# A change to a kernel

A Trainium2 kernel in raw Bass. Each change is traced through the code before it is run; then its result is given, and at the end why.

## The inputs

From the reference program:

~~~python
kernel_name = 'mk_adaln_ffn_d1_seqx_r8_3a8685'
~~~

The reference program's inputs, by name, type and shape:

~~~text
x: float32 [32, 32, 512]
itok_B_0_23: int32 [32]
L0_cond_W: float32 [512, 512]
L0_cond_b: float32 [512]
L0_cond_lora_As: float32 [32, 512, 16]
L0_cond_lora_Bs: float32 [32, 16, 512]
L0_ffn_router_w: float32 [512, 16]
L0_ffn_router_b: float32 [16]
L0_ffn_router_bias: float32 [16]
L0_ffn_ew1: float32 [16, 512, 128]
L0_ffn_eb1: float32 [16, 128]
L0_ffn_ew2: float32 [16, 512, 128]
L0_ffn_eb2: float32 [16, 128]
L0_ffn_ew3: float32 [16, 128, 512]
L0_ffn_eb3: float32 [16, 512]
L0_ffn_sw1: float32 [512, 256]
L0_ffn_sb1: float32 [256]
L0_ffn_sw2: float32 [512, 256]
L0_ffn_sb2: float32 [256]
L0_ffn_sw3: float32 [256, 512]
L0_ffn_sb3: float32 [512]
~~~

## The kernel

This version passes the check below. Parts that the changes do not touch are left out, as marked.

~~~python
from contextlib import ExitStack
import concourse.bass as bass
from concourse import mybir
# ... lines 4 to 9 stand in the diff
P = 128
SEQS, SEQ_LEN, DIM = 32, 32, 512
T = SEQS * SEQ_LEN
TILES = T // P
KC = DIM // P
SLOTS, RANK = 32, 16
LORA_SCALE = 32 / RANK
SEQ_PER_GROUP = P // RANK
GROUPS_L = SEQS * RANK // P
# ... lines 19 to 24 stand in the diff
W12 = KC * 2 * INTER
IC = SHARED // P
HALF = T // 2
XCHUNKS = GROUPS_L + 1
WARM_UP = 16
SHARED_OUT = TILES - 1
BIG = 3.0e38
UNROLL = 4
XT_RING = 4
EXPERTS_PER_LOAD = 4
ARENA_KIB = 180
LOOP_END = BLOCKS - BLOCKS % UNROLL
# ... lines 37 to 42 stand in the diff
    xt_rows = nc.dram_tensor("xt_rows", (T, DIM), F32, kind="Internal").ap()
    y_rows = nc.dram_tensor("y_rows", (K * T + BLOCKS * P, DIM), F32, kind="Internal").ap()
    with ExitStack() as ctx:
        def sb(name, shape, dt=F32):
            return ctx.enter_context(nc.sbuf_tensor(name, shape, dt))
        def sem(name):
            return ctx.enter_context(nc.semaphore(name))
        bank = [ctx.enter_context(nc.psum_tensor(f"bank{i}", [P, 512], F32)) for i in range(8)]
# ... lines 51 to 54 left out
        rb_sb = sb("rb_sb", [P, E])
        rbias_sb = sb("rbias_sb", [P, E])
        sb12_sb = sb("sb12_sb", [P, 2, IC])
# ... lines 58 to 66 left out
        yg_sb = at(0, "yg_sb", [P, TILES, K, DIM])
# ... lines 68 to 75 left out
        x_sb = at(112, "x_sb", [P, TILES, DIM])
# ... lines 77 to 83 left out
        sw3_raw = at(144, "sw3_raw", [P, IC, DIM])
        sw3_split = at(148, "sw3_h", [P, IC, DIM], F32R), at(144, "sw3_l", [P, IC, DIM], F32R)
# ... lines 86 to 89 left out
        onehot_off = at(152, "onehot_off", [P, K * TILES, P], F32R)
        hsT_sb = at(160, "hsT_sb", [P, IC, T])
        hsT_split = at(152, "hsT_h", [P, IC, T], F32R), at(160, "hsT_l", [P, IC, T], F32R)
        blk_tok = at(168, "blk_tok", [P, K * TILES, BPAD], F32R)
        blk_hit = at(172, "blk_hit", [P, K * TILES, BPAD])
        selpos = at(170, "selpos", [P, K, TILES, E])
        xg_sb = at(168, "xg_sb", [P, 4, DIM])
# ... lines 97 to 115 stand in the diff
        lora_row = sb("lora_row", [P, GROUPS_L], I32)
        lg = sb("lg", [P, TILES, E])
        lgs = sb("lgs", [P, TILES, E])
# ... lines 119 to 139 stand in the diff
        eid_f = sb("eid_f", [1, BPAD])
        top_f = sb("top_f", [1, 1])
        nused = sb("nused", [1, 1], I32)
        ngroups = sb("ngroups", [1, 1], I32)
        nused_even = sb("nused_even", [1, 1], I32)
        even16 = sb("even16", [1, 1])
# ... lines 146 to 157 stand in the diff
        slot_no = sb("slot_no", [P, BPAD])
        seq_in, small_in, x_in, b12_in, sw3_in = (
            sem("seq_in"), sem("small_in"), sem("x_in"), sem("b12_in"), sem("sw3_in"))
        condW_in = [sem(f"condW_in{k}") for k in range(KC)]
        xT_in = [sem(f"xT_in{c}") for c in range(XCHUNKS)]
        sw12_in, experts_in = sem("sw12_in"), sem("experts_in")
        lora_in = [sem(f"lora_in{g}") for g in range(GROUPS_L)]
        condW_hi, condW_done, rw_hi, rw_done = sem("condW_hi"), sem("condW_done"), sem("rw_hi"), sem("rw_done")
        xT_hi, xT_done, sw12_hi, sw12_done = sem("xT_hi"), sem("xT_done"), sem("sw12_hi"), sem("sw12_done")
        loraA_hi, loraA_done, loraB_hi, loraB_done = (
            sem("loraA_hi"), sem("loraA_done"), sem("loraB_hi"), sem("loraB_done"))
        lhT_hi, lhT_done, xtT_hi, xtT_done = sem("lhT_hi"), sem("lhT_done"), sem("xtT_hi"), sem("xtT_done")
        pool_step, consts_ready, consts_f = sem("pool_step"), sem("consts_ready"), sem("consts_f")
        lora_row_ready = sem("lora_row_ready")
        loraA_turned, lh_done, lh_masked = sem("loraA_turned"), sem("lh_done"), sem("lh_masked")
# ... lines 173 to 180 stand in the diff
            sem("left_ready"), sem("blk_hit_ready"), sem("blk_tok_ready"), sem("slot_row_ready"))
        slot_tok_ready, eid_ready, gate_ready, gateT_done, gateT_copied = (
            sem("slot_tok_ready"), sem("eid_ready"), sem("gate_ready"), sem("gateT_done"), sem("gateT_copied"))
        sh_gate_done, sh_up_done, sh_silu, sh_hidden = (
            sem("sh_gate_done"), sem("sh_up_done"), sem("sh_silu"), sem("sh_hidden"))
        gathered = [sem(f"gathered{s}") for s in range(4)]
        xg_turned, xgT_copied, a_done, pre_ready, act_ready, h_ready = (
            sem("xg_turned"), sem("xgT_copied"), sem("a_done"), sem("pre_ready"), sem("act_ready"), sem("h_ready"))
        h_turned, hT_copied, y_done, y_copied = sem("h_turned"), sem("hT_copied"), sem("y_done"), sem("y_copied")
        y_scattered = [sem(f"y_scattered{s}") for s in range(2)]
        shared_done, acc_shared, y_in = sem("shared_done"), sem("acc_shared"), [sem(f"y_in{i}") for i in range(TILES)]
        acc_done, out_stored = sem("acc_done"), sem("out_stored")
        def xt_place(i):
            return xt_ring[i % XT_RING // 2][:, i % 2, :]
# ... lines 195 to 201 stand in the diff
            return eng.value_load(eid[0:1, LOOP_AT:LOOP_AT + 1], min_val=FULL - UNROLL, max_val=LOOP_END - UNROLL)
        def blocks_left(eng):
            return eng.value_load(eid[0:1, LEFT_AT:LEFT_AT + 1], min_val=0, max_val=DRAINED)
        def each_group(eng, first, top, group):
# ... lines 206 to 221 left out
        def xT_chunk(c):
            return (0, slice(c * P, (c + 1) * P)) if c < 2 else (c - 1, slice(0, GT))
# ... lines 224 to 226 left out
        def _(sp):
# ... lines 228 to 242 left out
            sp.dma_start(rb_sb[:], router_b.partition_broadcast(P)).then_inc(small_in, 16)
            sp.dma_start(rbias_sb[:], router_bias.partition_broadcast(P)).then_inc(small_in, 16)
# ... lines 245 to 260 left out
            sp.wait_ge(sh_up_done, IC)
            sp.dma_start(b12_sb[:], b12.partition_broadcast(P)).then_inc(b12_in, 16)
            sp.wait_ge(sh_up_done, 2 * IC)
            for i in range(TILES):
                sp.wait_ge(y_copied, UNROLL + i)
                sp.dma_start(x_sb[:, i, :], x[i * P:(i + 1) * P, :]).then_inc(x_in, 16)
            sp.wait_ge(slot_row_ready, 1)
            even = sp.value_load(eid[0:1, EVEN_AT:EVEN_AT + 1], min_val=16 * FULL // 2, max_val=16 * (BLOCKS + 1) // 2)
            odd = sp.value_load(eid[0:1, ODD_AT:ODD_AT + 1], min_val=16 * FULL // 2, max_val=16 * BLOCKS // 2)
# ... lines 270 to 274 left out
            for i in range(TILES):
                sp.dma_start(yg_sb[:, i], y_rows[0:K * T, :].rearrange("(k i p) d -> i p k d", k=K, p=P)[i]
                             ).then_inc(y_in[i], 16)
            for n in range(TILES):
                i = out_order[n]
                sp.wait_ge(acc_done, n + 1)
                sp.dma_start(out[i * P:(i + 1) * P, :], x_sb[:, i, :]).then_inc(out_stored, 16)
            sp.wait_ge(out_stored, 16 * TILES)
        @block.gpsimd
        def _(pool):
            pool.iota(part_i[:], pattern=[[0, 1]], base=0, channel_multiplier=1).then_inc(consts_ready, 1)
            pool.iota(cols_i[:], pattern=[[1, P]], base=0, channel_multiplier=0).then_inc(consts_ready, 1)
            pool.iota(slot_no_i[:], pattern=[[P, BPAD]], base=0, channel_multiplier=1).then_inc(consts_ready, 1)
            pool.memset(ident[:], 0.0).then_inc(pool_step, 1)
# ... lines 289 to 302 stand in the diff
            def gather_lora(g):
                if g >= 2:
                    pool.wait_ge(loraA_turned, g - 1)
                    pool.wait_ge(loraB_done, g - 1)
                pool.indirect_dma_start(lora_raw[:, g % 2, :], None, lora,
                                        bass.IndirectOffsetOnAxis(ap=lora_row[:, g:g + 1], axis=0)).then_inc(lora_in[g], 16)
# ... lines 309 to 326 stand in the diff
                pool.wait_ge(xt_stored[s], 16 * TILES // XT_RING)
            def gather(b):
                if b >= 4:
                    pool.wait_ge(xg_turned, b - 3)
# ... lines 331 to 358 left out
            for i in range(SHARED_OUT):
                pool.wait_ge(scaled, K * (i + 1))
                pool.tensor_tensor(yg_sb[:, i, 0, :], yg_sb[:, i, 0, :], yg_sb[:, i, 1, :], ALU.add).then_inc(pair_added, 1)
        @block.scalar
        def _(act):
# ... lines 364 to 370 left out
            def hi_lora(g):
# ... lines 372 to 374 left out
                act.copy(loraA_split[0][:, g % 2], bank[5][:].rearrange("p (k r) -> p k r", k=KC)).then_inc(loraA_hi, 1)
# ... lines 376 to 381 left out
                    act.wait_ge(cond_done, 2 * g)
                act.copy(lhT_split[0][:], lhT_sb[:]).then_inc(lhT_hi, 1)
            def hi_xtT(i):
                act.wait_ge(xt_turned, i + 1)
# ... lines 386 to 391 stand in the diff
                hi_condW(k)
            hi_xT(1)
            hi_xT(2)
            hi_lora(0)
            hi_lhT(0)
            for i in range(TILES):
# ... lines 398 to 403 stand in the diff
                if i % 2 == 0 and g + 2 < XCHUNKS:
                    hi_xT(g + 2)
                if i == 1:
                    load_experts(act, 0, E // 2, w12_sb, w12)
                if i in (3, 4):
# ... lines 409 to 419 stand in the diff
                act.activation(sg_sb[:, u % 2, :], hidden_bank(u, 0)[:], ACT.Silu,
                               bias=sb12_sb[:, 0, u % IC:u % IC + 1]).then_inc(sh_silu, 1)
            def hi_hs(u):
# ... lines 423 to 428 stand in the diff
            for s in range(2):
# ... lines 430 to 437 stand in the diff
            def copy_xgT(b, s):
                act.wait_ge(xg_turned, b + 1)
                act.copy(xgT_sb[:, s % 2], bank[s % 2][:].rearrange("p (k t) -> p k t", k=KC)).then_inc(xgT_copied, 1)
# ... lines 441 to 443 left out
            def copy_hT(b, s):
                act.wait_ge(h_turned, b + 1)
                act.copy(hT_sb[:, s % 2, :], bank[4][:, 0:P]).then_inc(hT_copied, 1)
            def steps(b, s):
                copy_hT(b, s)
# ... lines 449 to 455 stand in the diff
            def group(b):
                for s in range(UNROLL):
                    steps(b + s, s)
# ... lines 459 to 464 left out
                        silu(top + (UNROLL + s + 1), s + 1)
            each_group(act, 0, top, group)
            drained(act, drain)
# ... lines 468 to 474 stand in the diff
            made = [0]
            def then(ins):
# ... lines 477 to 486 stand in the diff
            dve.wait_ge(seq_in, 16)
            then(dve.tensor_copy(slot_f[:], slot_i[:]))
            then(dve.tensor_scalar(slot_f2[:], slot_f[:], float(RANK), None, ALU.mult))
# ... lines 490 to 497 stand in the diff
            def lo_condW(k):
                dve.wait_ge(condW_hi, k + 1)
                rest(condW_split[1][:, k, :], condW_raw[:, k, :], condW_split[0][:, k, :], condW_done)
# ... lines 501 to 505 left out
            def lo_lora(g):
                dve.wait_ge(loraA_hi, g + 1)
                rest(loraA_split[1][:, g % 2], bank[5][:].rearrange("p (k r) -> p k r", k=KC),
# ... lines 509 to 511 left out
            def mask_lh(g):
                dve.wait_ge(lh_done, g + 1)
                dve.tensor_tensor(lhT_sb[:], bank[4][:, 0:GT], lmask[:].rearrange("p q r -> p (q r)"), ALU.mult
                                  ).then_inc(lh_masked, 1)
                dve.wait_ge(lhT_hi, g + 1)
                rest(lhT_split[1][:], lhT_sb[:], lhT_split[0][:], lhT_done)
            def lo_xtT(i):
                dve.wait_ge(xtT_hi, i + 1)
# ... lines 520 to 525 stand in the diff
                lo_condW(k)
            lo_xT(1)
            lo_xT(2)
            lo_lora(0)
            dve.wait_ge(consts_ready, 5)
# ... lines 531 to 534 left out
            rest(rw_split[:, :, 1, :], rw_raw[:], rw_split[:, :, 0, :], rw_done)
            for i in range(TILES):
                dve.wait_ge(cond_done, i + 1)
# ... lines 538 to 543 stand in the diff
                if i % 2 == 1 and g < GROUPS_L:
                    mask_lh(g)
                lo_xtT(i)
# ... lines 547 to 551 left out
            def hidden(u):
                dve.wait_ge(sh_up_done, u + 1)
                dve.wait_ge(sh_silu, u + 1)
                n, c = u // IC, u % IC
# ... lines 556 to 612 stand in the diff
            dve.tensor_tensor(blk_hit[:], blk_i[:].unsqueeze(2).to_broadcast([P, NJ, BPAD]),
                              cols_i[:, 0:BPAD].unsqueeze(1).to_broadcast([P, NJ, BPAD]), ALU.is_equal).then_inc(blk_hit_ready, 1)
            for j in range(0, NJ, NJ // 2):
# ... lines 616 to 634 stand in the diff
            then(dve.tensor_scalar(eid[0:1, LOOP_AT:LOOP_AT + 1], top_f[:], float(UNROLL), None, ALU.subtract))
            then(dve.tensor_scalar(eid[:, 0:BPAD], eid_f[:], float(E - 1), None, ALU.min))
            dve.wait_ge(left_ready, 1)
            dve.engine_nop().then_inc(eid_ready, 1)
            then(dve.tensor_scalar(slot_f32, slot_pair[:], float(K * T), None, ALU.add))
            then(dve.tensor_scalar(slot_empty, slot_pair[:], 0.0, None, ALU.is_equal))
            then(dve.tensor_tensor(slot_empty, slot_empty, slot_no[:], ALU.mult))
            then(dve.tensor_tensor(slot_row[:], slot_f32, slot_empty, ALU.add))
            then(dve.tensor_scalar(nused_even[:], nused[:], -2, None, ALU.bitwise_and))
# ... lines 644 to 651 stand in the diff
                dve.wait_ge(a_done, b + 1)
                dve.tensor_tensor(pre_sb[:, s % 2, :], bank[2 + s % 2][:, 0:2 * INTER],
                                  b12_sb[:, bass.ds(e * (2 * INTER), 2 * INTER)], ALU.add).then_inc(pre_ready, 1)
            def times_up(b, s):
                dve.wait_ge(act_ready, b + 1)
                dve.tensor_tensor(h_sb[:, s % 2, :], gl_sb[:, s % 2, :], pre_sb[:, s % 2, INTER:], ALU.mult).then_inc(h_ready, 1)
            def copy_y(b, s):
# ... lines 659 to 661 left out
                dve.tensor_copy(y_sb[:, s % 2, :], bank[5 + s % 2][:]).then_inc(y_copied, 1)
            add_bias(0, 0)
            times_up(0, 0)
            for b in range(UNROLL):
# ... lines 666 to 669 left out
                n, c = b // IC, b % IC
                unit = (slice(None), c, slice(n * HALF, (n + 1) * HALF))
                rest(hsT_split[1][unit], hsT_sb[unit], hsT_split[0][unit], hs_done)
                if b < IC:
# ... lines 674 to 690 left out
            def add_shared(i):
                dve.wait_ge(shared_done, i + 1)
                dve.tensor_tensor(x_sb[:, i, :], x_sb[:, i, :], shared_bank(i)[:], ALU.add).then_inc(acc_shared, 1)
            def add_experts(i):
                if i < SHARED_OUT:
                    dve.wait_ge(pair_added, i + 1)
                    dve.wait_ge(acc_shared, i + 1)
                    dve.tensor_tensor(x_sb[:, i, :], x_sb[:, i, :], yg_sb[:, i, 0, :], ALU.add).then_inc(acc_done, 1)
                    return
                dve.wait_ge(y_in[i], 16)
# ... lines 701 to 707 stand in the diff
                ins.then_inc(acc_done, 1)
            for i in range(TILES):
                add_shared(i)
# ... lines 711 to 722 left out
        def _(pe):
            def product(out, a, b, start, stop):
                for n, (p, q) in enumerate(((0, 0), (0, 1), (1, 0))):
                    mm = pe.matmul(out, a[p], b[q], start=(start and n == 0), stop=(stop and n == 2))
                return mm
# ... lines 728 to 739 left out
            def turn_lora(g):
                pe.wait_ge(lora_in[g], 16)
                for k in range(KC):
                    mm = pe.transpose(bank[5][:, k * P:(k + 1) * P], lora_raw[:, g % 2, k * P:(k + 1) * P], ident[:])
                mm.then_inc(loraA_turned, 1)
            def lora_h(g):
                pe.wait_ge(loraA_done, g + 1)
                pe.wait_ge(xT_done, g + 2)
                for k in range(KC):
                    mm = product(bank[4][:, 0:GT], [part[:, g % 2, k, :] for part in loraA_split],
                                 [part[:, k, :] for part in xT_split[g]],
                                 start=(k == 0), stop=(k == KC - 1))
                mm.then_inc(lh_done, 1)
# ... lines 753 to 759 left out
            def turn_xt(i):
                pe.wait_ge(xt_ready, i + 1)
                if i >= 2:
                    pe.wait_ge(xtT_done, i - 1)
                for k in range(KC):
                    mm = pe.transpose(bank[2 + i % 2][:, k * P:(k + 1) * P], xt_place(i)[:, k * P:(k + 1) * P], ident[:])
                mm.then_inc(xt_turned, 1)
            def logits(i):
                pe.wait_ge(xtT_done, i + 1)
                n, t = i * P // HALF, i * P % HALF
                hi, lo = xtT_split[n]
                for k in range(KC):
                    pe.matmul(bank[6][:, 2 * i * E:2 * (i + 1) * E], hi[:, k, t:t + P],
# ... lines 773 to 785 stand in the diff
                    if last == KC:
                        mm.then_inc((sh_gate_done, sh_up_done)[m], 1)
            pe.wait_ge(consts_ready, 4)
            for _ in range(WARM_UP):
                pe.transpose(bank[7][:, 0:P], ident[:], ident[:])
# ... lines 791 to 795 left out
            for i in range(TILES):
# ... lines 797 to 804 left out
                if i >= TILES - 2:
                    shared_up(0, (0,), (i - TILES + 2) * KC // 2, (i - TILES + 3) * KC // 2)
# ... lines 807 to 814 left out
                    pe.wait_ge(rw_done, 1)
                if i >= 1:
                    logits(i - 1)
# ... lines 818 to 837 stand in the diff
                    pe.wait_ge(onehots_ready, j // TILES + 1)
# ... lines 839 to 848 stand in the diff
                    mm.then_inc(gateT_done, 1)
            def turn_xg(b, s):
                pe.wait_ge(gathered[s % 4], ((b - s % 4) + 4) * 4)
                for k in range(KC):
                    mm = pe.transpose(bank[s % 2][:, k * P:(k + 1) * P], xg_sb[:, s % 4, k * P:(k + 1) * P], ident[:])
                mm.then_inc(xg_turned, 1)
            def expert_of(b):
                return pe.value_load(eid[0:1, bass.ds(b, 1)], min_val=0, max_val=E - 1)
            def up(b, s, e, first, last):
                if first == 0:
                    pe.wait_ge(xgT_copied, b + 1)
                for k in range(first, last):
                    mm = pe.matmul(bank[2 + s % 2][:, 0:2 * INTER], xgT_sb[:, s % 2, k, :],
                                   w12_sb[:, bass.ds(e * W12 + k * 2 * INTER, 2 * INTER)],
                                   start=(k == 0), stop=(k == KC - 1))
                if last == KC:
                    mm.then_inc(a_done, 1)
            def turn_h(b, s):
                pe.wait_ge(h_ready, b + 1)
                pe.transpose(bank[4][:, 0:P], h_sb[:, s % 2, :], ident[:]).then_inc(h_turned, 1)
            def down(b, s):
                e = expert_of(b)
# ... lines 871 to 873 left out
                pe.matmul(bank[5 + s % 2][:], hT_sb[:, s % 2, :], w3_sb[:, bass.ds(e * DIM, DIM)],
                          start=True, stop=True).then_inc(y_done, 1)
            def steps(b, s):
                e = expert_of(b + 1)
                up(b + 1, s + 1, e, 0, KC // 2)
                turn_h(b, s)
# ... lines 880 to 893 stand in the diff
            def group(b):
                for s in range(UNROLL):
                    steps(b + s, s)
            def drain(n):
                for s in range(n):
                    b = top + (UNROLL + s)
                    if s + 1 < n:
                        e = expert_of(b + 1)
                        up(b + 1, s + 1, e, 0, KC // 2)
                    turn_h(b, s)
                    if s + 2 < n:
                        turn_xg(b + 2, s + 2)
                    if s + 1 < n:
                        up(b + 1, s + 1, e, KC // 2, KC)
# ... lines 908 to 915 left out
            pe.wait_ge(sw3_done, IC)
            pe.wait_ge(hs_done, 2 * IC)
            for i in range(TILES):
                if i >= 4:
                    pe.wait_ge(acc_shared, i - 3)
                for c in range(IC):
# ... lines 922 to 925 left out
def kernel(x, itok_B_0_23, L0_cond_W, L0_cond_b, L0_cond_lora_As, L0_cond_lora_Bs, L0_ffn_router_w,
# ... lines 927 to 934 left out
    xf = np.asarray(x).reshape(T, DIM)
    w12 = np.concatenate([np.asarray(L0_ffn_ew1), np.asarray(L0_ffn_ew2)], axis=-1)
    w12 = w12.reshape(E, KC, P, 2 * INTER).transpose(0, 2, 1, 3).reshape(E, P, W12)
    laid = {
        "x": xf,
        "xT": xf.T.reshape(KC, P, T),
        "seq_slot": np.repeat(np.asarray(itok_B_0_23), RANK).reshape(GROUPS_L, P).T,
        "condWT": np.asarray(L0_cond_W).T.reshape(KC, P, DIM),
# ... lines 943 to 953 left out
        "sb12": np.stack([np.asarray(L0_ffn_sb1).reshape(IC, P).T, np.asarray(L0_ffn_sb2).reshape(IC, P).T], axis=1),
# ... lines 955 to 962 left out
    args.append(nc.dram_tensor("out_0", (T, DIM), F32, kind="ExternalOutput").ap())
# ... lines 964 to 966 left out
~~~

## The check

Each version is built for the chip and then run in the instruction-level simulator with its race detector on. The run must end, and the outputs must be finite and agree with the reference within bounds. A version can fail by a data race, a semaphore race, a deadlock, NaN or inf, wrong values, a read of memory that it has not written, or a refusal by the build. The simulator fills memory that was never written with NaN and refuses most reads of bytes that still belong to an earlier tile.

## Change 1, to the kernel above

~~~diff
--- before.py
+++ after.py
@@ -4,6 +4,8 @@
 F32 = mybir.dt.float32
 F32R = mybir.dt.float32r
 I32 = mybir.dt.int32
+U32 = mybir.dt.uint32
+BF16 = mybir.dt.bfloat16
 ALU = mybir.AluOpType
 ACT = mybir.ActivationFunctionType
 AX = mybir.AxisListType
@@ -19,6 +21,8 @@
 GT = T // GROUPS_L
 E, INTER, SHARED = 16, 128, 256
 GROUPS, PER_GROUP, LIM, K = 4, 4, 2, 2
+PAIRS = 4
+TOP = 8
 BLOCKS = (K * T + E * (P - 1)) // P
 FULL = K * T // P
 BPAD = 32
@@ -37,6 +41,7 @@
 DRAINED = BLOCKS - LOOP_END
 LOOP_AT, LEFT_AT, EVEN_AT, ODD_AT = range(BPAD, BPAD + 4)
 assert E // 2 == TILES == 2 * GROUPS_L
+assert K <= LIM and 2 * PAIRS == TILES and P == 1 << 7
 assert LOOP_END == 28 and DRAINED == UNROLL - 1 == 3 and FULL % UNROLL == 0
 def program(nc, x, xT, seq_slot, condWT, cond_b, lora, router_w, router_b, router_bias,
             w12, b12, w3, b3s, sw12, sb12, sw3, out):
@@ -97,19 +102,16 @@
         sg_sb = at(176, "sg_sb", [P, 2, HALF])
         ident = sb("ident", [P, P])
         ones = sb("ones", [P, P])
-        upper_r = sb("upper_r", [P, P], F32R)
-        ones_r = sb("ones_r", [P, P], F32R)
+        upper_b = sb("upper_b", [P, P], BF16)
+        ones_b = sb("ones_b", [P, P], BF16)
         lmask = sb("lmask", [P, SEQ_PER_GROUP, SEQ_LEN])
         tri16 = sb("tri16", [P, E, E])
-        tri4 = sb("tri4", [P, GROUPS, GROUPS])
         cols_i = sb("cols_i", [P, P], I32)
         cols = sb("cols", [P, P])
         part_i = sb("part_i", [P, 1], I32)
         part16_i = sb("part16_i", [P, 1], I32)
         part16 = sb("part16", [P, 1])
         slot_no_i = sb("slot_no_i", [P, BPAD], I32)
-        thr = sb("thr", [P, TILES])
-        desc = sb("desc", [P, E])
         slot_i = sb("slot_i", [P, GROUPS_L], I32)
         slot_f = sb("slot_f", [P, GROUPS_L])
         slot_f2 = sb("slot_f2", [P, GROUPS_L])
@@ -119,21 +121,18 @@
         ex = sb("ex", [P, TILES, E])
         sc = sb("sc", [P, TILES, E])
         sc1 = sb("sc1", [P, TILES, E])
+        best = sb("best", [P, TILES, TOP])
+        best_at = sb("best_at", [P, TILES, TOP], U32)
         tmp = sb("tmp", [P, TILES, E])
         red = sb("red", [P, TILES])
         red2 = sb("red2", [P, TILES])
-        gmax = sb("gmax", [P, TILES, GROUPS])
-        gcmp = sb("gcmp", [P, TILES, GROUPS, GROUPS])
-        geq = sb("geq", [P, TILES, GROUPS, GROUPS])
-        gpen = sb("gpen", [P, TILES, GROUPS])
         sel = sb("sel", [P, K, TILES, E])
-        val = sb("val", [P, K, TILES])
-        chosen = sb("chosen", [P, TILES, E], F32R)
+        chosen = sb("chosen", [P, TILES, E], BF16)
         gate = sb("gate", [P, TILES, E + 1])
         gateT = sb("gateT", [E + 1, T])
-        cnt = sb("cnt", [P, E])
+        padded_i = sb("padded_i", [P, E], I32)
+        padded = sb("padded", [P, E], I32)
         ncmp = sb("ncmp", [P, E, E])
-        nblk = sb("nblk", [P, E])
         base = sb("base", [P, E])
         ends = sb("ends", [P, E])
         ecmp = condb_sb[0:1, :].rearrange("p (b e) -> p b e", e=E)
@@ -146,12 +145,12 @@
         eid = sb("eid", [1, BPAD + 4], I32)
         rows_stored = sem("rows_stored")
         rank = lgs
-        pos = sb("pos", [P, K * TILES])
         pos_i = sb("pos_i", [P, K * TILES], I32)
         off_i = sb("off_i", [P, K * TILES], I32)
         blk_i = sb("blk_i", [P, K * TILES], I32)
         spent = ex[:].rearrange("p i e -> p (i e)")
-        slot_f32, slot_empty, pair_row = spent[:, 0:BPAD], spent[:, BPAD:2 * BPAD], spent[:, 2 * BPAD:2 * BPAD + K * TILES]
+        slot_f32, slot_empty = spent[:, 0:BPAD], spent[:, BPAD:2 * BPAD]
+        pair_row = sb("pair_row", [P, K * TILES])
         slot_pair = sb("slot_pair", [P, BPAD], I32)
         slot_tok = sb("slot_tok", [P, BPAD], I32)
         slot_row = sb("slot_row", [P, BPAD], I32)
@@ -173,8 +172,8 @@
         cond_done, xt_ready, xt_turned = sem("cond_done"), sem("xt_ready"), sem("xt_turned")
         xt_stored = [sem(f"xt_stored{s}") for s in range(XT_RING)]
         logits_done, shifted, exp_done, dve_step = sem("logits_done"), sem("shifted"), sem("exp_done"), sem("dve_step")
-        chosen_ready, ranks_done, onehots_ready, slots_done = (
-            sem("chosen_ready"), sem("ranks_done"), sem("onehots_ready"), sem("slots_done"))
+        chosen_ready, counts_done, ranks_done, onehots_ready, slots_done = (
+            sem("chosen_ready"), sem("counts_done"), sem("ranks_done"), sem("onehots_ready"), sem("slots_done"))
         hs_hi, hs_done, sw3_hi, sw3_done = sem("hs_hi"), sem("hs_done"), sem("sw3_hi"), sem("sw3_done")
         ahead_read, scaled, pair_added = sem("ahead_read"), sem("scaled"), sem("pair_added")
         left_ready, blk_hit_ready, blk_tok_ready, slot_row_ready = (
@@ -195,7 +194,7 @@
         def cond_bank(i):
             return bank[(0, 1, 7)[i % 3]]
         def hidden_bank(u, m):
-            return bank[((7, 0), (2, 3), (1, 5), (7, 0))[u][m]]
+            return bank[((7, 0), (2, 3), (1, 5), (7, 6))[u][m]]
         def shared_bank(i):
             return bank[(7, 0, 1, 2)[i % 4]]
         def last_group(eng):
@@ -289,14 +288,13 @@
             pool.memset(lmask[:], LORA_SCALE).then_inc(pool_step, 1)
             pool.memset(ones[:], 1.0).then_inc(pool_step, 1)
             pool.memset(tri16[:], 1.0).then_inc(pool_step, 1)
-            pool.memset(tri4[:], 1.0).then_inc(pool_step, 1)
-            pool.wait_ge(pool_step, 5)
+            pool.wait_ge(pool_step, 4)
             pool.affine_select(out=ident[:], in_=ident[:], compare_op=ALU.not_equal, fill=1.0, base=0,
                                pattern=[[-1, P]], channel_multiplier=1).then_inc(consts_ready, 1)
             pool.affine_select(out=lmask[:], in_=lmask[:], compare_op=ALU.is_ge, fill=0.0, base=0,
                                pattern=[[-RANK, SEQ_PER_GROUP], [0, SEQ_LEN]],
                                channel_multiplier=1).then_inc(pool_step, 1)
-            pool.wait_ge(pool_step, 6)
+            pool.wait_ge(pool_step, 5)
             pool.affine_select(out=lmask[:], in_=lmask[:], compare_op=ALU.is_ge, fill=0.0, base=RANK - 1,
                                pattern=[[RANK, SEQ_PER_GROUP], [0, SEQ_LEN]],
                                channel_multiplier=-1).then_inc(consts_ready, 1)
@@ -309,18 +307,16 @@
             pool.wait_ge(lora_row_ready, 1)
             gather_lora(0)
             gather_lora(1)
-            pool.affine_select(out=upper_r[:], in_=ones[:], compare_op=ALU.is_gt, fill=0.0, base=0,
+            pool.affine_select(out=upper_b[:], in_=ones[:], compare_op=ALU.is_gt, fill=0.0, base=0,
                                pattern=[[1, P]], channel_multiplier=-1).then_inc(consts_ready, 1)
-            pool.tensor_copy(ones_r[:], ones[:]).then_inc(consts_ready, 1)
+            pool.tensor_copy(ones_b[:], ones[:]).then_inc(consts_ready, 1)
             pool.affine_select(out=tri16[:], in_=tri16[:], compare_op=ALU.is_gt, fill=0.0, base=0,
                                pattern=[[1, E], [-1, E]], channel_multiplier=0).then_inc(consts_ready, 1)
-            pool.affine_select(out=tri4[:], in_=tri4[:], compare_op=ALU.is_gt, fill=0.0, base=0,
-                               pattern=[[1, GROUPS], [-1, GROUPS]], channel_multiplier=0).then_inc(consts_ready, 1)
             gather_lora(2)
             gather_lora(3)
             by_block = [P, K * TILES, BPAD]
             pool.wait_ge(blk_hit_ready, 1)
-            pool.tensor_tensor(blk_tok[:], blk_hit[:], pair_row.unsqueeze(2).to_broadcast(by_block), ALU.mult
+            pool.tensor_tensor(blk_tok[:], blk_hit[:], pair_row[:].unsqueeze(2).to_broadcast(by_block), ALU.mult
                                ).then_inc(blk_tok_ready, 1)
             pool.wait_ge(slot_tok_ready, 1)
             for s in range(XT_RING):
@@ -386,6 +382,10 @@
                 n, t = i * P // HALF, i * P % HALF
                 act.copy(xtT_split[n][0][:, :, t:t + P],
                          bank[2 + i % 2][:].rearrange("p (k t) -> p k t", k=KC)).then_inc(xtT_hi, 1)
+            def exps(q):
+                tiles = slice(2 * q, 2 * q + 2)
+                act.wait_ge(shifted, q + 1)
+                act.activation(ex[:, tiles], lgs[:, tiles], ACT.Exp).then_inc(exp_done, 1)
             hi_condW(0)
             hi_xT(0)
             for k in range(1, KC):
@@ -398,6 +398,8 @@
                 g = i // 2 + 1
                 if i % 2 == 0 and g < GROUPS_L:
                     hi_lora(g)
+                if i in (3, 5, 7):
+                    exps((i - 3) // 2)
                 if i % 2 == 1 and g < GROUPS_L:
                     hi_lhT(g)
                 hi_xtT(i)
@@ -409,11 +411,10 @@
                     if i == 3:
                         act.wait_ge(sw12_in, 16)
                     act.copy(sw12_split[0][:, i - 3], sw12_raw[:, i - 3]).then_inc(sw12_hi, 1)
-            act.wait_ge(shifted, 1)
-            act.activation(ex[:], lgs[:], ACT.Exp).then_inc(exp_done, 1)
+            exps(PAIRS - 1)
             for s in range(2, XT_RING):
                 act.wait_ge(xt_stored[s], 16 * TILES // XT_RING)
-            for u in range(2 * IC):
+            def gate_silu(u):
                 act.wait_ge(sh_gate_done, u + 1)
                 if u >= 2:
                     act.wait_ge(sh_hidden, u - 1)
@@ -423,6 +424,8 @@
                 act.wait_ge(sh_hidden, u + 1)
                 n, c = u // IC, u % IC
                 act.copy(hsT_split[0][:, c, n * HALF:(n + 1) * HALF], hsT_sb[:, c, n * HALF:(n + 1) * HALF]).then_inc(hs_hi, 1)
+            for u in range(3):
+                gate_silu(u)
             act.wait_ge(slots_done, 1)
             hi_hs(0)
             hi_hs(1)
@@ -430,8 +433,7 @@
                 act.wait_ge(xt_stored[s], 16 * TILES // XT_RING)
             act.wait_ge(sw3_in, 16)
             act.copy(sw3_split[0][:], sw3_raw[:]).then_inc(sw3_hi, 1)
-            hi_hs(2)
-            hi_hs(3)
+            gate_silu(3)
             for n in range(2):
                 act.wait_ge(gateT_done, n + 1)
                 act.copy(gateT[:, n * 512:(n + 1) * 512], bank[(4, 2)[n]][0:E + 1, :]).then_inc(gateT_copied, 1)
@@ -449,7 +451,9 @@
                 copy_xgT(b + 2, s + 2)
                 silu(b + 1, s + 1)
             copy_xgT(0, 0)
+            hi_hs(2)
             copy_xgT(1, 1)
+            hi_hs(3)
             silu(0, 0)
             act.wait_ge(eid_ready, 1)
             top = last_group(act)
@@ -468,7 +472,7 @@
             for i in range(SHARED_OUT):
                 act.wait_ge(y_in[i], 16)
                 for k in range(K):
-                    act.activation(yg_sb[:, i, k, :], yg_sb[:, i, k, :], ACT.Copy, scale=val[:, k, i:i + 1]
+                    act.activation(yg_sb[:, i, k, :], yg_sb[:, i, k, :], ACT.Copy, scale=best[:, i, k:k + 1]
                                    ).then_inc(scaled, 1)
         @block.vector
         def _(dve):
@@ -477,10 +481,10 @@
                 made[0] += 1
                 ins.then_inc(dve_step, 1)
                 dve.wait_ge(dve_step, made[0])
-            def over_tiles(ap):
-                return ap.unsqueeze(1).to_broadcast([P, TILES, E])
-            def over_experts(ap):
-                return ap.unsqueeze(2).to_broadcast([P, TILES, E])
+            def over_tiles(ap, n=TILES):
+                return ap.unsqueeze(1).to_broadcast([P, n, E])
+            def over_experts(ap, n=TILES):
+                return ap.unsqueeze(2).to_broadcast([P, n, E])
             dve.wait_ge(consts_ready, 3)
             then(dve.tensor_scalar(part16_i[:], part_i[:], RANK - 1, None, ALU.bitwise_and))
             then(dve.tensor_copy(part16[:], part16_i[:]))
@@ -490,8 +494,7 @@
             dve.tensor_scalar(lora_row[:], slot_f2[:], part16[:, 0:1], None, ALU.add).then_inc(lora_row_ready, 1)
             then(dve.tensor_copy(cols[:], cols_i[:]))
             then(dve.tensor_copy(slot_no[:], slot_no_i[:]))
-            then(dve.tensor_scalar(thr[:], cols[:, 0:TILES], float(P), None, ALU.mult))
-            then(dve.tensor_scalar(desc[:], cols[:, 0:E], -1.0, float(E), ALU.mult, ALU.add))
+            then(dve.tensor_scalar(pair_row[:], slot_no[:, 0:K * TILES], float(-K * T), None, ALU.add))
             dve.memset(gate[:, :, E:E + 1], 1.0).then_inc(consts_f, 1)
             def rest(lo, whole, hi, made_sem):
                 dve.tensor_tensor(lo, whole, hi.bitcast(F32), ALU.subtract).then_inc(made_sem, 1)
@@ -520,6 +523,33 @@
                 n, t = i * P // HALF, i * P % HALF
                 rest(xtT_split[n][1][:, :, t:t + P], bank[2 + i % 2][:].rearrange("p (k t) -> p k t", k=KC),
                      xtT_split[n][0][:, :, t:t + P], xtT_done)
+            logit_parts = bank[6][:, 0:TILES * 2 * E].rearrange("p (i m e) -> p i m e", m=2, e=E)
+            def shift_logits(q):
+                tiles = slice(2 * q, 2 * q + 2)
+                dve.wait_ge(logits_done, q + 1)
+                then(dve.tensor_tensor(lg[:, tiles], logit_parts[:, tiles, 0, :], over_tiles(rb_sb[:], 2), ALU.add))
+                then(dve.tensor_tensor(lg[:, tiles], logit_parts[:, tiles, 1, :], lg[:, tiles], ALU.add))
+                then(dve.tensor_reduce(red[:, tiles], lg[:, tiles], AX.X, ALU.max))
+                dve.tensor_tensor(lgs[:, tiles], lg[:, tiles], over_experts(red[:, tiles], 2), ALU.subtract).then_inc(shifted, 1)
+            def choose(q):
+                tiles = slice(2 * q, 2 * q + 2)
+                dve.wait_ge(exp_done, q + 1)
+                then(dve.tensor_reduce(red[:, tiles], ex[:, tiles], AX.X, ALU.add))
+                then(dve.reciprocal(red2[:, tiles], red[:, tiles]))
+                then(dve.tensor_tensor(tmp[:, tiles], ex[:, tiles], over_experts(red2[:, tiles], 2), ALU.mult))
+                then(dve.tensor_tensor(sc[:, tiles], tmp[:, tiles], over_tiles(rbias_sb[:], 2), ALU.add))
+                for i in range(2 * q, 2 * q + 2):
+                    made[0] += 1
+                    dve.max(best[:, i], sc[:, i]).then_inc(dve_step, 1)
+                dve.wait_ge(dve_step, made[0])
+                for i in range(2 * q, 2 * q + 2):
+                    made[0] += 1
+                    dve.max_index(best_at[:, i], best[:, i], sc[:, i]).then_inc(dve_step, 1)
+                dve.wait_ge(dve_step, made[0])
+                by_pick = [P, K, 2, E]
+                then(dve.tensor_tensor(sel[:, :, tiles], best_at[:, tiles, 0:K].rearrange("p i k -> p k i").unsqueeze(3).to_broadcast(by_pick),
+                                       cols_i[:, 0:E].unsqueeze(1).unsqueeze(1).to_broadcast(by_pick), ALU.is_equal))
+                dve.tensor_tensor(chosen[:, tiles], sel[:, 0, tiles], sel[:, 1, tiles], ALU.add).then_inc(chosen_ready, 1)
             lo_condW(0)
             lo_xT(0)
             for k in range(1, KC):
@@ -538,6 +568,10 @@
                 if i >= XT_RING:
                     dve.wait_ge(xt_stored[i % XT_RING], 16 * (i // XT_RING))
                 dve.tensor_tensor(xt_place(i), cond_bank(i)[:], condb_sb[:], ALU.add).then_inc(xt_ready, 1)
+                if i in (3, 5, 7):
+                    shift_logits((i - 3) // 2)
+                if i in (4, 6):
+                    choose((i - 4) // 2)
                 g = i // 2 + 1
                 if i % 2 == 0 and g < GROUPS_L:
                     lo_lora(g)
@@ -556,57 +590,20 @@
                 dve.scalar_tensor_tensor(out=hsT_sb[:, c, n * HALF:(n + 1) * HALF], in0=hidden_bank(u, 1)[:],
                                          scalar=sb12_sb[:, 1, c:c + 1], in1=sg_sb[:, u % 2, :],
                                          op0=ALU.add, op1=ALU.mult).then_inc(sh_hidden, 1)
-            dve.wait_ge(consts_ready, 9)
-            dve.wait_ge(logits_done, 1)
-            parts = bank[6][:, 0:TILES * 2 * E].rearrange("p (i m e) -> p i m e", m=2, e=E)
-            then(dve.tensor_tensor(lg[:], parts[:, :, 0, :], over_tiles(rb_sb[:]), ALU.add))
-            then(dve.tensor_tensor(lg[:], parts[:, :, 1, :], lg[:], ALU.add))
-            then(dve.tensor_reduce(red[:], lg[:], AX.X, ALU.max))
-            dve.tensor_tensor(lgs[:], lg[:], over_experts(red[:]), ALU.subtract).then_inc(shifted, 1)
-            dve.wait_ge(exp_done, 1)
-            then(dve.tensor_reduce(red[:], ex[:], AX.X, ALU.add))
-            then(dve.reciprocal(red2[:], red[:]))
-            then(dve.tensor_tensor(tmp[:], ex[:], over_experts(red2[:]), ALU.mult))
-            then(dve.tensor_tensor(sc[:], tmp[:], over_tiles(rbias_sb[:]), ALU.add))
-            then(dve.tensor_reduce(gmax[:], sc[:].rearrange("p i (g m) -> p i g m", m=PER_GROUP), AX.X, ALU.max))
-            pair = [P, TILES, GROUPS, GROUPS]
-            mine, other = gmax[:].unsqueeze(3).to_broadcast(pair), gmax[:].unsqueeze(2).to_broadcast(pair)
-            then(dve.tensor_tensor(gcmp[:], other, mine, ALU.is_gt))
-            then(dve.tensor_tensor(geq[:], other, mine, ALU.is_equal))
-            then(dve.tensor_tensor(geq[:], geq[:], tri4[:].unsqueeze(1).to_broadcast(pair), ALU.mult))
-            then(dve.tensor_tensor(gcmp[:], gcmp[:], geq[:], ALU.add))
-            then(dve.tensor_reduce(gpen[:], gcmp[:], AX.X, ALU.add))
-            then(dve.tensor_scalar(gpen[:], gpen[:], float(LIM), -BIG, ALU.is_ge, ALU.mult))
-            then(dve.tensor_tensor(sc1[:].rearrange("p i (g m) -> p i g m", m=PER_GROUP),
-                                   sc[:].rearrange("p i (g m) -> p i g m", m=PER_GROUP),
-                                   gpen[:].unsqueeze(3).to_broadcast([P, TILES, GROUPS, PER_GROUP]), ALU.add))
-            for k in range(K):
-                then(dve.tensor_reduce(val[:, k, :], sc1[:], AX.X, ALU.max))
-                then(dve.tensor_tensor(tmp[:], sc1[:], over_experts(val[:, k, :]), ALU.is_equal))
-                then(dve.tensor_tensor(tmp[:], tmp[:], over_tiles(desc[:]), ALU.mult))
-                then(dve.tensor_reduce(red[:], tmp[:], AX.X, ALU.max))
-                then(dve.tensor_tensor(sel[:, k], over_tiles(desc[:]), over_experts(red[:]), ALU.is_equal))
-                if k == 0:
-                    then(dve.scalar_tensor_tensor(out=sc1[:], in0=sel[:, 0], scalar=-BIG, in1=sc1[:],
-                                                  op0=ALU.mult, op1=ALU.add))
-            dve.tensor_tensor(chosen[:], sel[:, 0], sel[:, 1], ALU.add).then_inc(chosen_ready, 1)
-            then(dve.tensor_scalar(pair_row, slot_no[:, 0:K * TILES], float(-K * T), None, ALU.add))
+            choose(PAIRS - 2)
+            shift_logits(PAIRS - 1)
+            choose(PAIRS - 1)
             hidden(0)
-            hidden(1)
+            dve.wait_ge(counts_done, 1)
+            then(dve.tensor_scalar(padded_i[:], bank[6][:, TILES * 2 * E:TILES * 2 * E + E], float(P - 1), None, ALU.add))
+            then(dve.tensor_scalar(padded[:], padded_i[:], -P, None, ALU.bitwise_and))
+            dve.wait_ge(consts_ready, 8)
+            then(dve.tensor_tensor(ncmp[:], padded[:].unsqueeze(1).to_broadcast([P, E, E]), tri16[:], ALU.mult))
+            then(dve.tensor_reduce(base[:], ncmp[:], AX.X, ALU.add))
             dve.wait_ge(ranks_done, 1)
-            then(dve.tensor_reduce(cnt[:], bank[4][:, P:2 * P].rearrange("p (i e) -> p e i", e=E), AX.X, ALU.add))
-            cmp8 = [P, E, TILES]
-            then(dve.tensor_tensor(ncmp[:, :, 0:TILES], cnt[:].unsqueeze(2).to_broadcast(cmp8),
-                                   thr[:].unsqueeze(1).to_broadcast(cmp8), ALU.is_gt))
-            then(dve.tensor_reduce(nblk[:], ncmp[:, :, 0:TILES], AX.X, ALU.add))
-            then(dve.tensor_tensor(ncmp[:], nblk[:].unsqueeze(1).to_broadcast([P, E, E]), tri16[:], ALU.mult))
-            then(dve.tensor_reduce(base[:], ncmp[:], AX.X, ALU.add))
-            then(dve.scalar_tensor_tensor(out=rank[:], in0=over_tiles(base[:]), scalar=float(P),
-                                          in1=bank[4][:, 0:P].rearrange("p (i e) -> p i e", e=E),
-                                          op0=ALU.mult, op1=ALU.add))
+            then(dve.tensor_tensor(rank[:], bank[4][:, 0:P].rearrange("p (i e) -> p i e", e=E), over_tiles(base[:]), ALU.add))
             then(dve.tensor_tensor(selpos[:], sel[:], rank[:].unsqueeze(1).to_broadcast([P, K, TILES, E]), ALU.mult))
-            then(dve.tensor_reduce(pos[:], selpos[:].rearrange("p k i e -> p (k i) e"), AX.X, ALU.add))
-            then(dve.tensor_copy(pos_i[:], pos[:]))
+            then(dve.tensor_reduce(pos_i[:], selpos[:].rearrange("p k i e -> p (k i) e"), AX.X, ALU.add))
             then(dve.tensor_scalar(blk_i[:], pos_i[:], P.bit_length() - 1, None, ALU.arith_shift_right))
             then(dve.tensor_scalar(off_i[:], pos_i[:], P - 1, None, ALU.bitwise_and))
             NJ = K * TILES
@@ -616,19 +613,19 @@
                 by_offset = [P, NJ // 2, P]
                 dve.tensor_tensor(onehot_off[:, j:j + NJ // 2], off_i[:, j:j + NJ // 2].unsqueeze(2).to_broadcast(by_offset),
                                   cols_i[:].unsqueeze(1).to_broadcast(by_offset), ALU.is_equal).then_inc(onehots_ready, 1)
-            then(dve.tensor_tensor(tmp[:], sel[:, 0], over_experts(val[:, 0, :]), ALU.mult))
-            then(dve.tensor_tensor(sc1[:], sel[:, 1], over_experts(val[:, 1, :]), ALU.mult))
+            then(dve.tensor_tensor(tmp[:], sel[:, 0], over_experts(best[:, :, 0]), ALU.mult))
+            then(dve.tensor_tensor(sc1[:], sel[:, 1], over_experts(best[:, :, 1]), ALU.mult))
             dve.tensor_tensor(gate[:, :, 0:E], tmp[:], sc1[:], ALU.add).then_inc(gate_ready, 1)
+            hidden(1)
             dve.wait_ge(slots_done, 1)
             then(dve.tensor_copy(slot_pair[:], bank[6][:, 0:BPAD]))
             dve.tensor_scalar(slot_tok[:], slot_pair[:], T - 1, None, ALU.bitwise_and).then_inc(slot_tok_ready, 1)
             hidden(2)
-            hidden(3)
-            then(dve.tensor_tensor(ends[:], base[:], nblk[:], ALU.add))
+            then(dve.tensor_tensor(ends[:], base[:], padded[:], ALU.add))
             then(dve.tensor_tensor(ecmp, ends[0:1, :].unsqueeze(1).to_broadcast([1, BPAD, E]),
-                                   cols[0:1, 0:BPAD].unsqueeze(2).to_broadcast([1, BPAD, E]), ALU.is_le))
+                                   slot_no[0:1, 0:BPAD].unsqueeze(2).to_broadcast([1, BPAD, E]), ALU.is_le))
             then(dve.tensor_reduce(eid_f[:], ecmp, AX.X, ALU.add))
-            then(dve.tensor_copy(nused[:], ends[0:1, E - 1:E]))
+            then(dve.tensor_scalar(nused[:], ends[0:1, E - 1:E], 1.0 / P, None, ALU.mult))
             dve.tensor_scalar(eid[0:1, LEFT_AT:LEFT_AT + 1], nused[:], DRAINED, None, ALU.bitwise_and).then_inc(left_ready, 1)
             then(dve.tensor_scalar(ngroups[:], nused[:], LOOP_END, None, ALU.bitwise_and))
             then(dve.tensor_copy(top_f[:], ngroups[:]))
@@ -644,8 +641,9 @@
             then(dve.tensor_copy(even16[:], nused_even[:]))
             then(dve.tensor_scalar(even16[:], even16[:], 8.0, None, ALU.mult))
             then(dve.tensor_copy(eid[0:1, ODD_AT:ODD_AT + 1], even16[:]))
-            dve.scalar_tensor_tensor(out=eid[0:1, EVEN_AT:EVEN_AT + 1], in0=ends[0:1, E - 1:E], scalar=16.0,
+            dve.scalar_tensor_tensor(out=eid[0:1, EVEN_AT:EVEN_AT + 1], in0=ends[0:1, E - 1:E], scalar=16.0 / P,
                                      in1=even16[:], op0=ALU.mult, op1=ALU.subtract).then_inc(slot_row_ready, 1)
+            hidden(3)
             dve.wait_ge(b12_in, 16)
             def add_bias(b, s):
                 e = dve.value_load(eid[0:1, bass.ds(b, 1)], min_val=0, max_val=E - 1)
@@ -701,7 +699,7 @@
                 dve.wait_ge(acc_shared, i + 1)
                 for k in range(K):
                     ins = dve.scalar_tensor_tensor(out=x_sb[:, i, :], in0=yg_sb[:, i, k, :],
-                                                   scalar=val[:, k, i:i + 1], in1=x_sb[:, i, :],
+                                                   scalar=best[:, i, k:k + 1], in1=x_sb[:, i, :],
                                                    op0=ALU.mult, op1=ALU.add)
                     if k < K - 1:
                         then(ins)
@@ -773,13 +771,15 @@
                               rw_split[:, k].rearrange("p m e -> p (m e)"), start=(k == 0), stop=False)
                     mm = pe.matmul(bank[6][:, 2 * i * E:(2 * i + 1) * E], lo[:, k, t:t + P],
                                    rw_split[:, k, 0, :], start=False, stop=(k == KC - 1))
-                if i == TILES - 1:
+                if i % 2 == 1:
                     mm.then_inc(logits_done, 1)
             def shared_up(u, parts=(0, 1), first=0, last=KC):
                 n, c = u // IC, u % IC
                 if u == 3 and first == 0 and parts[0] == 0:
                     pe.wait_ge(sh_hidden, 1)
                 for m in parts:
+                    if u == 3 and m == 1:
+                        pe.wait_ge(slot_tok_ready, 1)
                     for k in range(first, last):
                         mm = product(hidden_bank(u, m)[:], [part[:, m, k, c * P:(c + 1) * P] for part in sw12_split],
                                      [part[:, k, :] for part in xtT_split[n]], start=(k == 0), stop=(k == KC - 1))
@@ -818,20 +818,22 @@
             shared_up(0, (1,), 0, KC // 2)
             logits(TILES - 1)
             shared_up(0, (1,), KC // 2, KC)
-            shared_up(1)
-            shared_up(2, (0,))
-            pe.wait_ge(chosen_ready, 1)
-            pe.wait_ge(consts_ready, 9)
-            flat = chosen[:].rearrange("p i e -> p (i e)")
-            pe.matmul(bank[4][:, 0:P], upper_r[:], flat, start=True, stop=False)
+            shared_up(1, (0,))
+            pe.wait_ge(chosen_ready, PAIRS)
+            pe.wait_ge(consts_ready, 8)
+            counts = bank[6][:, TILES * 2 * E:TILES * 2 * E + E]
+            for i in range(TILES):
+                mm = pe.matmul(counts, ones_b[:], chosen[:, i, :], start=(i == 0), stop=(i == TILES - 1))
+            mm.then_inc(counts_done, 1)
+            pe.matmul(bank[4][:, 0:P], upper_b[:], chosen[:].rearrange("p i e -> p (i e)"), start=True, stop=False)
             for i in range(TILES - 1):
                 n = TILES - 1 - i
-                pe.matmul(bank[4][:, (i + 1) * E:P], ones_r[:], chosen[:, i, :].unsqueeze(1).to_broadcast([P, n, E]),
-                          start=False, stop=(i == TILES - 2))
-            pe.matmul(bank[4][:, P:2 * P], ones_r[:], flat, start=True, stop=True).then_inc(ranks_done, 1)
-            shared_up(2, (1,))
-            shared_up(3, (0,))
-            shared_up(3, (1,), 0, KC // 2)
+                mm = pe.matmul(bank[4][:, (i + 1) * E:P], ones_b[:], chosen[:, i, :].unsqueeze(1).to_broadcast([P, n, E]),
+                               start=False, stop=(i == TILES - 2))
+            mm.then_inc(ranks_done, 1)
+            shared_up(1, (1,))
+            shared_up(2, (0,))
+            shared_up(2, (1,), 0, KC // 2)
             pe.wait_ge(blk_tok_ready, 1)
             for j in range(K * TILES):
                 if j % TILES == 0:
@@ -839,10 +841,11 @@
                 mm = pe.matmul(bank[6][:, 0:BPAD], onehot_off[:, j, :], blk_tok[:, j, :],
                                start=(j == 0), stop=(j == K * TILES - 1))
             mm.then_inc(slots_done, 1)
-            shared_up(3, (1,), KC // 2, KC)
+            shared_up(2, (1,), KC // 2, KC)
+            shared_up(3)
             pe.wait_ge(consts_f, 1)
             pe.wait_ge(gate_ready, 1)
-            pe.wait_ge(sh_hidden, 2)
+            pe.wait_ge(sh_silu, 2)
             for i in range(TILES):
                 mm = pe.transpose(bank[(4, 2)[i // 4]][0:E + 1, (i % 4) * P:(i % 4 + 1) * P], gate[:, i, :], ident[:])
                 if i % 4 == 3:
@@ -880,14 +883,18 @@
                 turn_xg(b + 2, s + 2)
                 up(b + 1, s + 1, e, KC // 2, KC)
                 down(b, s)
-            pe.wait_ge(sh_hidden, 4)
+            pe.wait_ge(sh_silu, 3)
             pe.wait_ge(slot_tok_ready, 1)
             pe.wait_ge(gateT_copied, 2)
             turn_xg(0, 0)
-            turn_xg(1, 1)
             pe.wait_ge(eid_ready, 1)
             pe.wait_ge(experts_in, 16 * ((E + E // 2) // EXPERTS_PER_LOAD + E // 2 // 2))
-            up(0, 0, expert_of(0), 0, KC)
+            pe.wait_ge(sh_hidden, 2)
+            e0 = expert_of(0)
+            up(0, 0, e0, 0, KC // 2)
+            turn_xg(1, 1)
+            up(0, 0, e0, KC // 2, KC)
+            pe.wait_ge(sh_hidden, 4)
             for b in range(UNROLL):
                 steps(b, b)
             top = last_group(pe)
~~~

### Trace

1. The diff, in order:
   - New dtypes, PAIRS=4, TOP=8 and an assert.
   - `upper_b`, `ones_b` and `chosen` become BF16. `tri4`, `thr`, `desc` and the group buffers go.
   - `best`, `best_at`, `padded_i`, `padded` and a separate `pair_row` arrive.
   - A `counts_done` semaphore is added. `hidden_bank(3,1)` moves from bank 0 to bank 6.
   - Pool constants: thresholds 4 and 5, `consts_ready` total 8.
   - ACT: `exps(q)` per pair, `gate_silu` reordered, `hi_hs(2)` and `hi_hs(3)` later.
   - DVE: `shift_logits(q)` and `choose(q)` inside the tile loop, positions in padded rows, `hidden` calls moved.
   - PE: `logits_done` per odd tile, counts in bank 6 columns 256:272, ranks in bank 4, shared-up and first-block order changed.

2. Does dropping the group limit change the choice? With K=2 and LIM=2, the best expert is in the best group. The second is either in that group or is the maximum of the second group. The unrestricted top two are the same, apart from ties between groups. `dve.max` on 16 scores gives 8 values and `max_index` their places. `best[:, i, 0:2]` replaces `val`, bias included as before.

3. Constants. Pool memsets are now ident, lmask, ones and tri16, so 4. The first lmask select makes 5, matching `wait_ge(pool_step, 5)`. `consts_ready` gets 3 iotas, ident 4, lmask 5, upper_b 6, ones_b 7, tri16 8. PE and DVE wait for 8. `choose` uses `cols_i`, covered by the earlier wait for 3. These counts agree.

4. Arithmetic. A count of 1 gives 128, and `& -128` gives 128. A count of 128 gives 255, then 128. A count of 0 gives 127, then 0. `base` is thus in rows, and rank is base plus prefix. `slot_no[0,b]` is 128b, so `ends <= 128b` counts experts as before. `nused` is ends/128, exact. EVEN is 16/P times ends minus `even16`, the same value as before. `pair_row` is 128c+p-2048, as before. The 0/1 values are exact in BF16 and products go to fp32 PSUM. Values hold.

5. `pos_i` takes an add-reduce straight into I32. Sums hold one nonzero term per row, below 2^24, so the number is exact. The output is 4 bytes wide; the Trainium skill does not say that a builder objects.

6. Bank 6 reuse for counts and slots. PE waits `chosen_ready` 4, which follows `shift_logits(3)`, so logits are read. DVE reads counts into `padded_i` with `then` before making any onehot, and slots wait for `onehots_ready`. `shared_up(3)` with m=1 waits `slot_tok_ready`, after `slot_pair` is copied. All three handovers are ordered.

7. Could the new waits deadlock? DVE trip 3 needs `logits_done` 1, from `logits(1)` in PE trip 2, which needs `xtT_done` 2. ACT trip 3 then needs `shifted` 1, and DVE trip 4 needs `exp_done` 1. At trip 7, `logits_done` 3 comes from `logits(5)` in PE trip 6. After the loop, `choose(2)` uses the third exp, `shift_logits(3)` the fourth signal. Later, `hidden(1)` needs only up 2 and silu 2. `gate_silu(3)` needs `sh_hidden` 2 and gate 4. PE's gate 4 comes after slots. `eid_ready` precedes `hidden(3)`, so PE can turn block 1, which releases ACT's `hi_hs(3)`. No printed cycle appears.

8. Banks at the first blocks. `turn_xg(0)` uses bank 0, last read by `hidden(0)`. `turn_xg(1)` uses bank 1, read by silu 3. `up(0)` uses bank 2, free after silu 2 and `gateT_copied`. The bank 5 and 6 writes follow `sh_hidden` 4. Closed by `pe.wait_ge(sh_silu, 3)` and `pe.wait_ge(sh_hidden, 4)`.

9. SBUF overlays. `hsT_h` at 152 lies over `onehot_off`, and `hi_hs(0)` still follows `slots_done`. `rank` is `lgs`, whose last ACT read precedes `choose(3)`. `slot_f32` over `ex` is DVE after DVE. The wait for `small_in` is in lines left out.

10. Pairwise logits in bank 6: is PE still writing the bank while DVE reads a finished pair? Tile i occupies columns 32i:32i+32, so pair 0 is 0:64 and tile 2 is 64:96, all in one 2 KiB bank and on all 128 partitions. `logits_done` reaches 1 after `logits(1)`. DVE trip 3 then issues two reads of `logit_parts[:, 0:2]`. PE trip 3 issues `logits(2)`, whose only printed wait is `xtT_done` 3, given by `lo_xtT(2)` in DVE trip 2, before those reads.

11. Does another wait close step 10? If `turn_xt(3)` comes first, it needs `xt_ready` 4. DVE issues that instruction immediately before `shift_logits(0)`, so it releases PE before the reads, not after. `logits(3)` needs `lo_xtT(3)` and is held, but `logits(2)` is not. The middle case repeats: `shift_logits(1)` in trip 5 against `logits(4)`, which needs `xtT_done` 5 from trip 4. The last loop case is `shift_logits(2)` in trip 7 against `logits(6)`, which needs 7 from trip 6. `shift_logits(3)` follows the final logits and is clean. Formerly the sole increment came after tile 7, so no read could meet a write.

12. Are disjoint columns enough? The Trainium skill's PSUM page says TensorE writing and VectorE reading one bank and quadrant together collide even at disjoint columns, and that guarding must be by bank and quadrant. Its rule describes exactly this pair of accesses. The byte ranges themselves do not overlap, so a detector of bytes alone would stay silent.

13. Weighing: values, counts and wait cycles close. The remaining fault is the unordered same-bank pair in steps 10 to 12, in three loop trips. The forecast is a PSUM bank conflict, with reserve because only the bank is shared.

Verdict before the run: it fails with a data race (chance of passing: 42 in 100).

### Result

The version was refused by the build.

~~~text
ValueError: Not accumulating in float32! This might be a precision bug. Fix or silence `with nc.allow_low_precision(reason=...):`
  line 971, in kernel: program(nc, *args)
  line 477, in program: @block.vector
  line 606, in _: then(dve.tensor_reduce(pos_i[:], selpos[:].rearrange("p k i e -> p (k i) e"), AX.X, ALU.add))
~~~

## Trying a fix

The message's line 606 is the add-reduce of `selpos` into `pos_i`; 477 and 971 are the block and the caller. `pos_i` is I32, and the builder wants float32 for an added reduction. Step 5 weighed this line and passed it, because each sum over E=16 holds at most one nonzero term and is exact. The refusal goes by dtype, not by those values. The change set it off by deleting the F32 `pos` and the `tensor_copy` that converted it. This repair supplies a float32 sum before the conversion. `red` has only TILES=8 columns against K * TILES=16, so `pos` is restored. The other printed add-reduces write `red`, `base` and `eid_f`, all F32; `padded_i` and `nused` come from `tensor_scalar`, so neither needs mending.

~~~diff
--- before.py
+++ after.py
@@ -146,4 +146,5 @@
         rows_stored = sem("rows_stored")
         rank = lgs
+        pos = sb("pos", [P, K * TILES])
         pos_i = sb("pos_i", [P, K * TILES], I32)
         off_i = sb("off_i", [P, K * TILES], I32)
@@ -604,5 +605,6 @@
             then(dve.tensor_tensor(rank[:], bank[4][:, 0:P].rearrange("p (i e) -> p i e", e=E), over_tiles(base[:]), ALU.add))
             then(dve.tensor_tensor(selpos[:], sel[:], rank[:].unsqueeze(1).to_broadcast([P, K, TILES, E]), ALU.mult))
-            then(dve.tensor_reduce(pos_i[:], selpos[:].rearrange("p k i e -> p (k i) e"), AX.X, ALU.add))
+            then(dve.tensor_reduce(pos[:], selpos[:].rearrange("p k i e -> p (k i) e"), AX.X, ALU.add))
+            then(dve.tensor_copy(pos_i[:], pos[:]))
             then(dve.tensor_scalar(blk_i[:], pos_i[:], P.bit_length() - 1, None, ALU.arith_shift_right))
             then(dve.tensor_scalar(off_i[:], pos_i[:], P - 1, None, ALU.bitwise_and))
~~~

The sum now lands in F32 and a copy makes the exact integers, as before the change. `pos` takes 64 bytes per partition, less than the change freed, and `then` counts the extra instruction itself. The refusal came before the PE block was built, so faults there may still show. The main reserve is the pairwise reading of bank 6 while PE writes other columns of it, which the refused build never reached. Chance of passing: 66 in 100.

The patched version failed with a data race.

~~~text
PsumBankConflict: PSUM bank conflict (core 0): PE WRITE(bank6) and the earlier DVE READ(bank6) both use PSUM bank 6, partitions 0-31, and nothing orders them: the earlier instruction is DVE instruction #39 and engine PE is only synchronized with DVE instructions through #37. Two engines may not access one 2048-byte PSUM bank within the same 32-partition quadrant at the same time, reads included and whether or not their bytes overlap (here partitions 0-127 on DVE and 0-127 on PE): the bank is one single-ported RAM per partition and the hardware does not arbitrate. On trn2 the NEFF runs to completion and NRT reports TRAINIUM_NC_ERROR_TYPE_PSUM_COLLISION (NRT_EXEC_COMPLETED_WITH_ERR, code 1004), a colliding read can return corrupted data and a colliding Activation or DVE write is mostly dropped; measured for every pairing of a PE write, an Activation read or write and a DVE read or write in one block, clean across quadrants and across banks. Order the two with a semaphore wait, or put them on different banks. (neuron-cc's scheduler fences such pairs, in a pass concourse does not run; Ti
~~~

### A second try, on top of the first

The first cause was right: the refusal is gone, and a fault it hid shows. This is the pair in steps 10 to 12: DVE READ and PE WRITE of bank 6. Instruction #39 is likely a read in `shift_logits(0)`, with PE synchronized only through #37, likely the `xt_ready` add just before it. `logits(2)` writes columns 64:96 while DVE may read 0:64. The change caused it by signalling `logits_done` per pair; it recurs at `logits(4)` and `logits(6)`. PE must wait until the earlier pair is read. `shifted` serves, since its increment follows both reads behind `then`. Tiles 2, 4 and 6 wait for 1, 2 and 3. The odd tile follows on PE in order, and `chosen_ready` covers pair 3. The wait goes inside `logits`, so it covers every call.

~~~diff
--- before.py
+++ after.py
@@ -768,4 +768,6 @@
                 pe.wait_ge(xtT_done, i + 1)
                 n, t = i * P // HALF, i * P % HALF
+                if i >= 2 and i % 2 == 0:
+                    pe.wait_ge(shifted, i // 2)
                 hi, lo = xtT_split[n]
                 for k in range(KC):
~~~

Each later pair's first write now follows the reads of the pair before it. `shift_logits(0)` needs `logits_done` 1 from `logits(1)`, so the wait closes no printed cycle; the same holds for the other two. The risk is a left-out line: the product that feeds `xt_ready` 4, 6 and 8 must precede `logits(2)`, `logits(4)` and `logits(6)` on PE, as #37 suggests. Another hidden conflict could also show. Chance of passing: 82 in 100.

The patched version passed the check.

The run confirms both patches together, in the simulator and not on a chip. The float32 `pos` cures the refusal for the check, and the wait on `shifted` cures the bank conflict. The wait gives up the overlap of a pair's reads with the next pair's first logits. Reading #37 and #39 as particular lines, and placing the product that feeds `xt_ready` before `logits`, guessed at left-out lines.

## Why change 1 failed

The rule of the refusal comes from the message: the builder refuses an added reduction that does not end in float32, whatever the values, unless it stands inside `nc.allow_low_precision(reason=...)`. Before the change these lines were protected by the F32 `pos` and the `tensor_copy` that converted it afterwards.

The second rule is in the Trainium skill's page on PSUM: TensorE writing and VectorE reading one bank and quadrant must be ordered, even at disjoint columns. Before the change, the one `logits_done` increment after tile 7 kept every read of the logits, then through `parts`, behind every logits write. `logits_done` per pair orders a pair's writes before its reads, but not the next pair's writes after them.

On a chip. The build refuses this version, so no program exists and nothing reaches a chip.

The trace in hindsight. Step 5 went wrong. It reached the right line, tested the output's value and width, and then passed it. The check counts a refusal by the build as a failure, and the diff shows the F32 `pos` replaced by an I32 output in an add-reduce. Exact values did not show that the builder would accept it.

Steps 10 to 12 traced a real second fault, but a refusal by the build comes before any run, so the forecast of a data race named the wrong first failure. Once the refusal was cured, the simulator reported the bank 6 pair. Step 12's remark holds for a detector of bytes alone, but this detector goes by bank and quadrant. The reserve in step 13, "because only the bank is shared", was therefore not warranted.

To carry over. When a change folds a conversion into an add-reduce by giving the reduce an integer output, check the output's dtype against the builder's low-precision check before arguing that the values are exact. Exact sums do not satisfy a check that goes by dtype; they can be a reason to give to `nc.allow_low_precision`, which the message offers as the other way out. When a change splits one completion signal into several, also check that the next part's writes wait for the reads of the part before it wherever two engines make these accesses in one PSUM bank and 32-partition quadrant.
